# A change to a kernel

A Trainium2 kernel in Tile for eight cores. Each change is traced through the code before it is run; then its result is given, and at the end why.

## The inputs

From the reference program:

~~~python
kernel_name = 'mk_hybrid_d1_jaxref_r8_34913c'
~~~

The reference program's inputs, by name, type and shape, before any split over the cores:

~~~text
L0_attn_a_x: bfloat16 [16, 256, 128]
L0_attn_a_rms_w: bfloat16 [128]
L0_attn_a_in_W: bfloat16 [128, 512]
L0_attn_a_in_b: bfloat16 [512]
L0_attn_a_conv_w: bfloat16 [256, 4]
L0_attn_a_conv_b: bfloat16 [256]
L0_attn_a_A_log: bfloat16 [256, 16]
L0_attn_a_dbc_W: bfloat16 [256, 48]
L0_attn_a_dbc_b: bfloat16 [48]
L0_attn_a_dup_W: bfloat16 [16, 256]
L0_attn_a_dup_b: bfloat16 [256]
L0_attn_a_out_W: bfloat16 [256, 128]
L0_attn_a_out_b: bfloat16 [128]
L0_attn_b_W_in: bfloat16 [512, 128]
L0_attn_b_b_in: bfloat16 [512]
L0_attn_b_W_out: bfloat16 [128, 128]
L0_attn_b_b_out: bfloat16 [128]
L0_ffn_gate_w: bfloat16 [16, 128]
L0_ffn_expert_bias: bfloat16 [16]
L0_ffn_w_gate: bfloat16 [16, 128, 128]
L0_ffn_w_up: bfloat16 [16, 128, 128]
L0_ffn_w_down: bfloat16 [16, 128, 128]
L0_ffn_shared_gate_w: bfloat16 [128, 128]
L0_ffn_shared_up_w: bfloat16 [128, 128]
L0_ffn_shared_down_w: bfloat16 [128, 128]
~~~

## The kernel

This version passes the check below.

~~~python
import numpy as np
import ml_dtypes
import concourse.bass as bass
from concourse import mybir
BF = mybir.dt.bfloat16
F32 = mybir.dt.float32
HF = mybir.dt.float16
ALU = mybir.AluOpType
AF = mybir.ActivationFunctionType
AX = mybir.AxisListType.X
ET = mybir.EngineType
SILU, LNEXP, SQRT = "silu_and_others", "natural_log_exp_and_others", "sqrt_and_others"
def input_shard_spec():
    return {"L0_attn_a_x": (("core_a", "core_b", "hbm"), None, None)}
def kernel(tc, ins, outs):
    nc = tc.nc
    V, S, G, T, Q = nc.vector, nc.scalar, nc.gpsimd, nc.tensor, nc.sync
    bf = ml_dtypes.bfloat16
    NB, NT, E = 2, 256, 16
    x_in = ins["L0_attn_a_x"]
    out = outs[0]
    ident_d = nc.inline_tensor(np.eye(128, dtype=np.float32).astype(bf), name="ident_c")
    cst = tc.sbuf_pool(name="cst", bufs=1)
    wk = tc.sbuf_pool(name="wk", bufs=2)
    one = tc.sbuf_pool(name="one", bufs=1)
    pw = tc.psum_pool(name="pw", bufs=6)
    pa = tc.psum_pool(name="pa", bufs=2)
    with cst as cst, wk as wk, one as one, pw as pw, pa as pa, \
            tc.manual_schedule(engines={ET.Activation, ET.SP, ET.DVE, ET.Pool, ET.PE}), \
            nc.allow_low_precision("bf16 operands, fp32 accumulation"), \
            nc.allow_non_contiguous_dma(reason="small parameter loads"):
        x0s = []
        for b in range(NB):
            x0 = cst.tile([128, 2, 128], BF, name=f"x0_{b}")
            Q.dma_start(out=x0[:], in_=x_in[b, :, :].rearrange("(p c) d -> p c d", c=2))
            x0s.append(x0)
        ident = cst.tile([128, 128], BF, name="ident")
        S.dma_start(out=ident[:], in_=ident_d[:, :])
        inW = cst.tile([128, 512], BF, name="inW")
        S.dma_start(out=inW[:], in_=ins["L0_attn_a_in_W"][:, :])
        cwb = wk.tile([128, 256, 4], BF, name="cwb", tag="hc", bufs=4)
        S.dma_start(out=cwb[:], in_=ins["L0_attn_a_conv_w"][:, :].unsqueeze(0).to_broadcast([128, 256, 4]))
        def col(name, key, n):
            t = cst.tile([128, n], BF, name=name)
            Q.dma_start(out=t[:], in_=ins[key][:].rearrange("(n p) -> p n", p=128))
            return t
        rmsw_b = col("rmsw_b", "L0_attn_a_rms_w", 1)
        inb_b = col("inb_b", "L0_attn_a_in_b", 4)
        cvb_b = col("cvb_b", "L0_attn_a_conv_b", 2)
        cwn_b = cst.tile([128, 2, 4], BF, name="cwn_b")
        G.dma_start(out=cwn_b[:], in_=ins["L0_attn_a_conv_w"][:, :].rearrange("(h p) k -> p h k", p=128))
        dbcW = cst.tile([128, 2, 49], BF, name="dbcW")
        V.memset(dbcW[:], 0.0)
        dsrc = ins["L0_attn_a_dbc_W"][:, :].rearrange("(h p) n -> p h n", p=128)
        S.dma_start(out=dbcW[:, :, 0:16], in_=dsrc[:, :, 0:16])
        S.dma_start(out=dbcW[:, :, 17:49], in_=dsrc[:, :, 16:48])
        dbcb = cst.tile([49, 1], BF, name="dbcb")
        V.memset(dbcb[:], 1.0)
        Q.dma_start(out=dbcb[0:16, :], in_=ins["L0_attn_a_dbc_b"][0:16].rearrange("(n o) -> n o", o=1))
        Q.dma_start(out=dbcb[17:49, :], in_=ins["L0_attn_a_dbc_b"][16:48].rearrange("(n o) -> n o", o=1))
        dupW = cst.tile([17, 256], BF, name="dupW")
        S.dma_start(out=dupW[0:16, :], in_=ins["L0_attn_a_dup_W"][:, :])
        S.dma_start(out=dupW[16:17, :], in_=ins["L0_attn_a_dup_b"][:].rearrange("(o n) -> o n", o=1))
        alog = cst.tile([128, 2, 16], BF, name="alog")
        Q.dma_start(out=alog[:], in_=ins["L0_attn_a_A_log"][:, :].rearrange("(h p) n -> p h n", p=128))
        def bcrow(name, key, n, eng=Q):
            t = cst.tile([128, n], BF, name=name)
            eng.dma_start(out=t[:], in_=ins[key][:].unsqueeze(0).to_broadcast([128, n]))
            return t
        outb = bcrow("outb", "L0_attn_a_out_b", 128, S)
        outW = cst.tile([128, 2, 128], BF, name="outW")
        mhalf = cst.tile([128, 4], F32, name="mhalf")
        G.memset(mhalf[:], -0.5)
        ones1 = cst.tile([1, 128], BF, name="ones1")
        identh = cst.tile([128, 128], HF, name="identh")
        rmsw = cst.tile([128, 1], F32, name="rmsw")
        Wc = cst.tile([128, 4, 256], HF, name="Wc")
        inb = cst.tile([128, 4], F32, name="inb")
        cwn = cst.tile([128, 2, 4], F32, name="cwn")
        corr = cst.tile([128, 2, 3], F32, name="corr")
        x1b = cst.tile([128, 2], F32, name="x1b")
        dbcbf = cst.tile([49, 1], F32, name="dbcbf")
        negA = cst.tile([128, 2, 16], F32, name="negA")
        WT = {nm: cst.tile([128, 17, 128], BF, name=nm + "_T") for nm in ("w_gate", "w_up", "w_down")}
        WinT = cst.tile([128, 512], BF, name="WinT")
        WoT = cst.tile([128, 128], BF, name="WoT")
        gwT = cst.tile([128, 16], BF, name="gwT")
        eb2 = cst.tile([128, 16], F32, name="eb2")
        bin_r = cst.tile([1, 512], BF, name="bin_r")
        late = {}
        def late_loads():
            Q.dma_start(out=outW[:], in_=ins["L0_attn_a_out_W"][:, :].rearrange("(h p) n -> p h n", p=128))
            late["ebias"] = bcrow("ebias", "L0_ffn_expert_bias", 16)
            late["bout"] = bcrow("bout", "L0_attn_b_b_out", 128)
            Q.dma_start(out=bin_r[:], in_=ins["L0_attn_b_b_in"][:].rearrange("(o n) -> o n", o=1))
            Q.dma_start_transpose(out=gwT[:], in_=ins["L0_ffn_gate_w"][:, :])
            for nm in ("w_gate", "w_up", "w_down"):
                Q.dma_start_transpose(out=WT[nm][:, 16, :], in_=ins["L0_ffn_shared_" + nm[2:] + "_w"][:, :])
                Q.dma_start_transpose(out=WT[nm][:, 0:16, :].rearrange("d e i -> d (e i)"),
                                      in_=ins["L0_ffn_" + nm][:, :, :].rearrange("e i d -> (e i) d"))
            Q.dma_start_transpose(out=WinT[:], in_=ins["L0_attn_b_W_in"][:, :])
            Q.dma_start_transpose(out=WoT[:], in_=ins["L0_attn_b_W_out"][:, :])
        AF_ = cst.tile([128, 2, 2 * 16 * 32 + 2], BF, name="AQK")
        AQ = AF_[:, 0, 2:1026].rearrange("p (c h r) -> p c h r", c=2, h=16)
        AK = AF_[:, 1, 0:1024].rearrange("p (c h r) -> p c h r", c=2, h=16)
        Vgs = [cst.tile([128, 2, 16, 9], BF, name=f"Vg{b}") for b in range(NB)]
        class Ev:
            t = None
            def set(self, dt=0.0):
                self.t = now[0] + dt
        now = [0.0]
        free = {"V": 0.0, "A": 0.0, "P": 0.0, "T": 0.0}
        table = [None]
        streams = []
        def use_table(nm):
            if nm and table[0] != nm:
                S.preload_act_table_set(nm)
                table[0] = nm
        slots = {"bx": [0.0] * 3, "hc": [0.0] * 4, "adec": [0.0] * 6, "dist": [0.0] * 4}
        def piece(eng, dur, delay=0.0, ev=(), tab=None, need=None, pe=0.0, pr=None, shy=0.0):
            durs = dur if isinstance(dur, tuple) else (dur,)
            return (eng, durs, delay, tuple(ev), tab, need, pe, pr, shy)
        def release(nm):
            slots[nm].append(now[0])
        def fork(gen, prio, t=None):
            st = [prio, gen, now[0] if t is None else t, None]
            st[3] = next(gen, None)
            if st[3] is not None:
                streams.append(st)
        def streams_prio(prio):
            cur[0][0] = prio
        cur = [None]
        def pump():
            while streams:
                best = None
                for st in streams:
                    eng, durs, delay, evs, tab, need, pe, pr, shy = st[3]
                    if any(e.t is None for e in evs) or (need and not slots[need]):
                        continue
                    ready = max([st[2]] + [e.t for e in evs]) + delay
                    if need:
                        ready = max(ready, min(slots[need]))
                    pend = 0.0
                    if pe:
                        pend = max(ready, free["T"]) + pe
                        ready = max(ready, pend + 0.06)
                    opts = []
                    for e, d in zip(eng, durs):
                        b = max(ready, free[e])
                        sw = 0.0
                        if e == "A" and tab and table[0] != tab:
                            b = max(ready, free[e] + 1.3)
                            sw = 1.3
                        opts.append((b + d + (shy if e == "A" else 0.0), b, e, sw, b + d))
                    _, b, e, sw, end = min(opts)
                    if pr == 0 and sw:
                        continue
                    pr = st[0] if pr is None else pr
                    hold = ((1.0 if e == "A" else 0.5) * (end - b) + sw) * (pr - 1) if e != "T" else 0.7 * (pr - 1)
                    key = (round(b + hold, 2), pr, end)
                    if best is None or key < best[0]:
                        best = (key, st, b, end, e, pend)
                if best is None:
                    raise RuntimeError("no stream can go on")
                _, st, b, end, e, pend = best
                if st[3][5]:
                    slots[st[3][5]].remove(min(slots[st[3][5]]))
                if e == "A":
                    use_table(st[3][4])
                free[e] = end
                if pend:
                    free["T"] = pend
                now[0] = end
                st[2] = pend or end
                cur[0] = st
                try:
                    st[3] = st[1].send(e)
                except StopIteration:
                    streams.remove(st)
        def late_memsets():
            G.memset(ones1[:], 1.0)
            G.memset(AF_[:], 0.0)
            G.memset(AQ[:, :, :, 10:12], 1.0)
            G.memset(AK[:, :, :, 8:10], 0.25)
            for b in range(NB):
                G.memset(Vgs[b][:], 1.0)
        def ln_stats(x, nm, rows):
            st = wk.tile([128, 2, 6], F32, name="st" + nm)
            mv = wk.tile([128, 2, 2], F32, name="mv" + nm)
            for c in range(2):
                V.bn_stats(out=st[:, c, :], in_=x[:, c, :])
            for c in range(2):
                V.bn_aggr(out=mv[:, c, :], in_=st[:, c, :])
            n = len(rows)
            ve = wk.tile([128, 2, n], F32, name="ve" + nm)
            for i, (mu, ad) in enumerate(rows):
                V.tensor_scalar(out=ve[:, :, i:i + 1], in0=mv[:, :, 1:2], scalar1=mu, scalar2=ad, op0=ALU.mult, op1=ALU.add)
            rs = wk.tile([128, 2, n], F32, name="rs" + nm)
            G.tensor_tensor(out=rs[:].rearrange("p c n -> p (c n)"), in0=ve[:].rearrange("p c n -> p (c n)"),
                            in1=mhalf[:, 0:2 * n], op=ALU.pow)
            return mv, rs
        def normed(x, mv, rs, i, nm, dt=HF):
            t = wk.tile([128, 2, 128], dt, name=nm, bufs=1 if dt == F32 else 2)
            eng = G if dt == F32 else V
            for c in range(2):
                eng.tensor_scalar(out=t[:, c, :], in0=x[:, c, :], scalar1=mv[:, c, 0:1], scalar2=rs[:, c, i:i + 1],
                                op0=ALU.subtract, op1=ALU.mult)
            return t
        def transp2(src, nm):
            ps = pw.tile([128, 2, 128], HF, name="tps" + nm, tag="w")
            for c in range(2):
                T.transpose(out=ps[:, c, :], in_=src[:, c, :], identity=identh[:])
            return ps
        def pre_stats(b):
            x0 = x0s[b]
            e1, e2 = 1e-5, 1e-6
            mv, rs = ln_stats(x0, "A", [(1.0, e1), (1.0 + e2, e1 * e2)])
            hT = wk.tile([128, 3 + NT], HF, name="hT")
            V.memset(hT[:, 0:3], 0.0)
            return dict(b=b, x0=x0, mv=mv, rs=rs, hT=hT)
        def pre_h(m):
            h = normed(m["x0"], m["mv"], m["rs"], 1, "hA")
            m["tp"] = transp2(h, "A")
        def pre_hT(m):
            V.tensor_scalar(out=m["hT"][:, 3:].rearrange("m (p c) -> m c p", c=2), in0=m["tp"][:], scalar1=rmsw[:], scalar2=None, op0=ALU.mult)
        def wc(k):
            V.tensor_tensor(out=Wc[:, k, :], in0=inW[:, 0:256], in1=cwb[:, :, k], op=ALU.mult)
        def consts():
            G.tensor_copy(out=inb[:], in_=inb_b[:])
            G.tensor_tensor(out=cwn[:], in0=cwn_b[:], in1=inb[:, 0:2].unsqueeze(2).to_broadcast([128, 2, 4]), op=ALU.mult)
            G.tensor_copy(out=corr[:, :, 2:3], in_=cwn[:, :, 0:1])
            G.tensor_tensor(out=corr[:, :, 1:2], in0=corr[:, :, 2:3], in1=cwn[:, :, 1:2], op=ALU.add)
            G.tensor_tensor(out=corr[:, :, 0:1], in0=corr[:, :, 1:2], in1=cwn[:, :, 2:3], op=ALU.add)
            G.tensor_tensor(out=x1b[:].unsqueeze(2), in0=corr[:, :, 0:1], in1=cwn[:, :, 3:4], op=ALU.add)
            G.tensor_tensor(out=x1b[:], in0=x1b[:], in1=cvb_b[:], op=ALU.add)
            G.tensor_copy(out=dbcbf[:], in_=dbcb[:])
        def pre_px(m, hf):
            hT = m["hT"]
            if hf == 0:
                m["px"] = pw.tile([128, 2, NT], F32, name="px", tag="w")
            for k in range(4):
                T.matmul(out=m["px"][:, hf, :], lhsT=Wc[:, k, 128 * hf:128 * hf + 128], rhs=hT[:, k:k + NT], start=(k == 0), stop=(k == 3))
        def pre_x1(m):
            px = m["px"]
            for hf in range(2):
                V.tensor_tensor(out=px[:, hf, 0:3], in0=px[:, hf, 0:3], in1=corr[:, hf], op=ALU.subtract)
            pre_silu(m)
        def pre_silu(m):
            px = m["px"]
            x1 = m["x1"] = wk.tile([128, 2, NT], HF, name="x1T")
            for hf in range(2):
                S.activation(out=x1[:, hf, :], in_=px[:, hf, :], func=AF.Silu, bias=x1b[:, hf:hf + 1])
        def pre_dbc(m):
            b, x1 = m["b"], m["x1"]
            pd = pw.tile([49, NT], F32, name="pd", tag="w")
            for hf in range(2):
                T.matmul(out=pd[:], lhsT=dbcW[:, hf, :], rhs=x1[:, hf, :], start=(hf == 0), stop=(hf == 1))
            dbc = wk.tile([49, NT], HF, name="dbcT")
            V.tensor_scalar(out=dbc[:], in0=pd[:], scalar1=dbcbf[:], scalar2=None, op0=ALU.add)
            bcd = nc.dram_tensor(f"bcd{b}", [32, NT], HF)
            Q.dma_start(out=bcd[:, :], in_=dbc[17:49, :])
            m["BC"] = BC = []
            for i in range(2):
                t = wk.tile([128, 16, NT], HF, name=f"bc{i}", tag="bc", bufs=4)
                for z in range(0, 16, 4):
                    Q.dma_start(out=t[:, z:z + 4, :], in_=bcd[16 * i + z:16 * i + z + 4, :].unsqueeze(0).to_broadcast([128, 4, NT]))
                BC.append(t)
            pu = m["pu"] = pw.tile([128, 2, NT], F32, name="pu", tag="w")
            for hf in range(2):
                T.matmul(out=pu[:, hf, :], lhsT=dupW[:, 128 * hf:128 * hf + 128], rhs=dbc[0:17, :], start=True, stop=True)
        def pre_g(m):
            pg = m["pg"] = pw.tile([128, 2, NT], F32, name="pg", tag="w")
            for hf in range(2):
                T.matmul(out=pg[:, hf, :], lhsT=inW[:, 256 + 128 * hf:384 + 128 * hf], rhs=m["hT"][:, 3:], start=True, stop=True)
        def pre_sg(m):
            pg = m["pg"]
            sg = m["sg"] = wk.tile([128, 2, NT], HF, name="sgT")
            for hf in range(2):
                S.activation(out=sg[:, hf, :], in_=pg[:, hf, :], func=AF.Silu, bias=inb[:, 2 + hf:3 + hf])
        def pre_base(m):
            base = m["base"] = wk.tile([128, 2, 128], F32, name="baseA", tag="base", bufs=3)
            xn = normed(m["x0"], m["mv"], m["rs"], 0, "xnA", F32)
            G.tensor_tensor(out=base[:], in0=xn[:], in1=m["x0"][:], op=ALU.add)
            G.tensor_tensor(out=base[:], in0=base[:], in1=outb[:].unsqueeze(1).to_broadcast([128, 2, 128]), op=ALU.add)
        def sp_abs(m):
            m["ab"] = ab = wk.tile([128, 2, NT], F32, name="ab", tag="sq", bufs=1)
            for hf in range(2):
                S.activation(out=ab[:, hf], in_=m["pu"][:, hf], func=AF.Abs)
        def sp_log(m):
            ab = m["ab"]
            for hf in range(2):
                S.activation(out=ab[:, hf], in_=ab[:, hf], func=AF.Exp, scale=-1.0)
            for hf in range(2):
                S.activation(out=ab[:, hf], in_=ab[:, hf], func=AF.Ln, bias=1.0)
        def sp_dl(m):
            pu, ab = m["pu"], m["ab"]
            m["dl"] = dl = pw.tile([128, 2, NT], F32, name="dl", tag="w")
            m["dx"] = dx = wk.tile([128, 2, NT], HF, name="dx")
            for hf in range(2):
                V.scalar_tensor_tensor(out=dl[:, hf], in0=pu[:, hf], scalar=0.0, in1=ab[:, hf], op0=ALU.max, op1=ALU.add)
        def sp_dx(m):
            for hf in range(2):
                V.tensor_tensor(out=m["dx"][:, hf], in0=m["dl"][:, hf], in1=m["x1"][:, hf], op=ALU.mult)
        def mamba_exps(m, pr):
            for g in range(8):
                hf, q = divmod(g, 4)
                yield piece("A", 1.43, 0.1, [m["ev_dl"]], LNEXP, "adec")
                if aring:
                    a = m["a", g] = aring.pop(0)
                else:
                    a = m["a", g] = wk.tile([128, 4, NT], F32, name="adec", bufs=6)
                    G.memset(a[:, :, 0:1], 0.0)
                for n in range(4):
                    S.activation(out=a[:, n, 1:], in_=m["dl"][:, hf, 1:], func=AF.Exp,
                                 scale=negA[:, hf, 4 * q + n:4 * q + n + 1])
                m["ev_x", g].set()
        def mamba_bx(m, g):
            hf, q = divmod(g, 4)
            bx = m["bx", g] = wk.tile([128, 4, NT], HF, name="bx", bufs=3)
            V.tensor_tensor(out=bx[:], in0=m["BC"][0][:, 4 * q:4 * q + 4, :],
                            in1=m["dx"][:, hf, :].unsqueeze(1).to_broadcast([128, 4, NT]), op=ALU.mult)
        def mamba_hc(m, g):
            hf, q = divmod(g, 4)
            yield piece("V" if g == 7 else "P", 0.62 if g == 7 else 2.08, 0.13, (), None, "hc")
            bx = m["bx", g]
            hc = wk.tile([128, 4, NT], HF, name="hc", bufs=4)
            eng = V if g == 7 else G
            eng.tensor_tensor(out=hc[:], in0=bx[:], in1=m["BC"][1][:, 4 * q:4 * q + 4, :], op=ALU.mult)
            release("bx")
            yield piece("T", 0.7, 0.1 if g == 7 else 2.5 if m["b"] and g < 6 else 1.0, [m["ev_acc", g - 1]] if g else [])
            release("hc")
            for n in range(4):
                T.matmul(out=m["py"][:, hf, :], lhsT=identh[:], rhs=hc[:, n, :],
                         start=(q + n == 0), stop=(q == 3 and n == 3))
            m["ev_acc", g].set()
        def mamba(m, pr, ev_out, res):
            for g in range(8):
                for k in ("ev_x", "ev_acc"):
                    m.setdefault((k, g), Ev())
            m["ev_dl"] = Ev()
            fork(mamba_exps(m, pr), pr)
            if m["b"]:
                yield piece("V", 0.07, 0.0)
                V.tensor_tensor(out=m["px"][:, :, 0:3], in0=m["px"][:, :, 0:3], in1=corr[:], op=ALU.subtract)
                yield piece("A", 2.9, 0.1, [m0["ev_x", 3]], SILU)
                pre_silu(m)
                pre_sg(m0)
                pre_sg(m)
                yield piece("T", 0.5, -1.8)
                pre_dbc(m)
                m["ev_bc"].set(8.5)
                yield piece("A", 1.8, 0.5, (), LNEXP)
                sp_abs(m)
                sp_log(m)
                yield piece("V", 1.5)
            sp_dl(m)
            m["ev_dl"].set(-0.6)
            yield piece("V", 0.6)
            sp_dx(m)
            m["py"] = pa.tile([128, 2, NT], F32, name="py", tag="a")
            yg = m["yg"] = wk.tile([128, 2, NT], HF, name="yg")
            yield piece("V", 0.6, 0.0, [m["ev_bc"]], None, "bx")
            mamba_bx(m, 0)
            for g in range(8):
                if g < 7:
                    yield piece("V", 0.6, 0.0, (), None, "bx")
                    mamba_bx(m, g + 1)
                yield piece("V", 2.2, 0.1, [m["ev_x", g]])
                bx = m["bx", g]
                V.tensor_tensor_scan(out=bx[:].rearrange("p n t -> p (n t)"),
                                     data0=m["a", g][:].rearrange("p n t -> p (n t)"),
                                     data1=bx[:].rearrange("p n t -> p (n t)"),
                                     initial=0.0, op0=ALU.mult, op1=ALU.add)
                release("adec")
                fork(mamba_hc(m, g), pr)
                if g == 5:
                    yield piece("V", 0.34, 0.0, [m["ev_acc", 3]])
                    V.tensor_tensor(out=yg[:, 0, :], in0=m["py"][:, 0, :], in1=m["sg"][:, 0, :], op=ALU.mult)
            yield piece("V", 0.34, 0.5, [m["ev_acc", 7]])
            V.tensor_tensor(out=yg[:, 1, :], in0=m["py"][:, 1, :], in1=m["sg"][:, 1, :], op=ALU.mult)
            yield piece("T", 0.4, 0.1)
            po = pw.tile([128, 2, 128], F32, name="po", tag="w")
            for c in range(2):
                for hf in range(2):
                    T.matmul(out=po[:, c, :], lhsT=yg[:, hf, :].rearrange("d (p c) -> d c p", c=2)[:, c, :], rhs=outW[:, hf, :],
                             start=(hf == 0), stop=(hf == 1))
            yield piece("V", 0.34, 0.1)
            x1o = wk.tile([128, 2, 128], F32, name="xres", tag="xr", bufs=4)
            V.tensor_tensor(out=x1o[:], in0=po[:], in1=m["base"][:], op=ALU.add)
            res["x"] = x1o
            ev_out.set()
        def ln_emit(x, nm, rows, res):
            yield piece("V", 0.35 + 0.7, 0.13)
            st = wk.tile([128, 2, 6], F32, name="st" + nm)
            mv = wk.tile([128, 2, 2], F32, name="mv" + nm)
            for c in range(2):
                V.bn_stats(out=st[:, c, :], in_=x[:, c, :])
            for c in range(2):
                V.bn_aggr(out=mv[:, c, :], in_=st[:, c, :])
            n = len(rows)
            ve = wk.tile([128, 2, n], F32, name="ve" + nm)
            for i, (mu, ad) in enumerate(rows):
                V.tensor_scalar(out=ve[:, :, i:i + 1], in0=mv[:, :, 1:2], scalar1=mu, scalar2=ad, op0=ALU.mult, op1=ALU.add)
            yield piece("P", 0.33 + 0.33 * n, 0.1)
            rs = wk.tile([128, 2, n], F32, name="rs" + nm)
            G.tensor_tensor(out=rs[:].rearrange("p c n -> p (c n)"), in0=ve[:].rearrange("p c n -> p (c n)"),
                            in1=mhalf[:, 0:2 * n], op=ALU.pow)
            yield piece("V", 0.52, 0.1)
            xn = normed(x, mv, rs, n - 1, "xn" + nm)
            yield piece("T", 0.22, 0.1)
            ps = transp2(xn, nm)
            yield piece("V", 0.2, 0.1)
            xT = wk.tile([128, 256], HF, name="xT" + nm)
            V.tensor_copy(out=xT[:], in_=ps[:].rearrange("d c p -> d (c p)"))
            res.update(mv=mv, rs=rs, xT=xT)
        groups = [[16]] + [list(range(i, i + 2)) for i in range(0, 16, 2)]
        def ffn_mm(f, kind, w, prev):
            for gi, g in enumerate(groups):
                n = len(g)
                yield piece("T", 0.2 * n, 0.0, [f["ev_cb", 0] if f["late"] and kind == "pu" else f["ev_tanh"]] + ([f[prev, gi - 2]] if gi >= 2 else [])
                            + ([f["ev_pu", gi - 3]] if gi >= 3 and kind == "ph" and f["last"] and not f["late"] else []))
                ps = f[kind, gi] = pw.tile([128, 2, 256], F32, name=kind, tag="w")
                for i, e in enumerate(g):
                    T.matmul(out=ps[:, i, :], lhsT=WT[w][:, e, :], rhs=f["xT"][:], start=True, stop=True)
                f["ev_" + kind, gi].set(0.06)
        def ffn_gate(f, pr):
            sg = f["sg"] = wk.tile([128, 17, 256], HF, name="sgF")
            for gi, g in enumerate(groups):
                n = len(g)
                yield piece("A", 0.05 + 0.214 * n, 0.0, [f["ev_ph", gi]], SILU)
                S.activation(out=sg[:, g[0]:g[0] + n, :], in_=f["ph", gi][:, 0:n, :], func=AF.Silu)
                f["ev_g", gi].set()
            f["ev_gates"].set()
        def ffn_up(f, pr):
            b = f["b"]
            for gi, g in enumerate(groups):
                n = len(g)
                yield piece("V", 0.07 + 0.266 * n, 0.1, [f["ev_g", gi], f["ev_pu", gi]])
                if gi == 0:
                    t = f["t", 4] = wk.tile([128, 1, 256], HF, name="ttS", tag=f"ttS{b}", bufs=1)
                    o = 0
                else:
                    q, o = divmod(g[0], 4)
                    if o == 0:
                        f["t", q] = wk.tile([128, 4, 256], HF, name="ttF", tag=f"ttF{b}", bufs=4)
                    t = f["t", q]
                V.tensor_tensor(out=t[:, o:o + n, :], in0=f["pu", gi][:, 0:n, :], in1=f["sg"][:, g[0]:g[0] + n, :], op=ALU.mult)
                f["ev_u", gi].set()
                if gi == 0:
                    fork(ffn_down(f, 4), pr)
                elif o == 2:
                    fork(ffn_comb(f, q), pr - 0.1)
        def ffn_up_late(f, pr):
            b = f["b"]
            for gi, g in enumerate(groups):
                n = len(g)
                q, o = (4, 0) if gi == 0 else divmod(g[0], 4)
                yield piece("V", 0.07 + 0.266 * n, 0.1, [f["ev_pu", gi]] + ([f["ev_cb", q]] if gi else []))
                if o == 0:
                    f["t", q] = wk.tile([128, 1 if q == 4 else 4, 256], HF, name="ttF",
                                        tag=f"ttS{b}" if q == 4 else f"ttF{b}", bufs=1 if q == 4 else 4)
                t = f["t", q]
                if q == 4:
                    V.tensor_copy(out=t[:], in_=f["pu", gi][:, 0:1, :])
                else:
                    V.tensor_tensor(out=t[:, o:o + n, :], in0=f["pu", gi][:, 0:n, :], in1=f["cB"][:, g[0]:g[0] + n, :], op=ALU.mult)
                f["ev_u", gi].set()
                if q == 4 or o == 2:
                    fork(ffn_sg(f, q), 1.5)
        def ffn_sg(f, q):
            e = yield piece(f["ceng"] if q < 4 else "V", (0.6, 2.1) if q < 4 else 0.2, 0.13,
                            [f["ev_g", 0]] if q == 4 else [f["ev_g", 2 * q + 2]])
            t = f["t", q]
            eng = V if e == "V" else G
            g0, n = (16, 1) if q == 4 else (4 * q, 4)
            eng.tensor_tensor(out=t[:], in0=t[:], in1=f["sg"][:, g0:g0 + n, :], op=ALU.mult)
            yield from ffn_down(f, q)
        def ffn_down(f, q):
            yield piece("T", 0.7 if q < 4 else 0.2, 0.1 if f["nd"] == 4 else 1.0, [f["ev_d0"]] if q < 4 else [])
            if q == 4:
                f["py"] = pa.tile([128, 2, 128], F32, name="pyF", tag="a")
            f["nd"] += 1
            es = [16] if q == 4 else list(range(4 * q, 4 * q + 4))
            for i, e in enumerate(es):
                for c in range(2):
                    T.matmul(out=f["py"][:, c, :], lhsT=f["t", q][:, i, 128 * c:128 * c + 128], rhs=WT["w_down"][:, e, :],
                             start=(q == 4 and c == 0), stop=(f["nd"] == 5 and i == 3), skip_group_check=True)
            if q == 4:
                f["ev_d0"].set()
            if f["nd"] == 5:
                f["ev_d"].set()
        def ffn_comb(f, q):
            e = yield piece(f["ceng"], (0.6, 2.1)[:len(f["ceng"])], 0.13, [f["ev_cb", q]])
            t = f["t", q]
            eng = V if e == "V" else G
            eng.tensor_tensor(out=t[:], in0=t[:], in1=f["cB"][:, 4 * q:4 * q + 4, :], op=ALU.mult)
            yield from ffn_down(f, q)
        def ffn(x, b, li, last, pr, ev_out, res, ev_gate=None, ceng="V"):
            f = dict(b=b, ev_tanh=Ev(), ev_d0=Ev(), ev_d=Ev(), nd=0, ceng=ceng, last=last, late=ev_gate is not None, ev_gates=Ev() if last else res["ev_gates"])
            for gi in range(len(groups)):
                for k in ("ev_g", "ev_ph", "ev_pu", "ev_u"):
                    f[k, gi] = Ev()
            for q in range(4):
                f["ev_cb", q] = Ev()
            yield from ln_emit(x, "F", [(1.0, 1e-5)], f)
            xT = f["xT"]
            yield piece("T", 0.05, 0.1)
            pgt = pw.tile([128, 2, 16], F32, name="pgt", tag="w")
            for c in range(2):
                T.matmul(out=pgt[:, c, :], lhsT=xT[:, 128 * c:128 * c + 128], rhs=gwT[:], start=True, stop=True)
            yield piece("A", 0.1, 0.1, (), LNEXP if ev_gate else SILU, pr=0 if ev_gate else None)
            sc = wk.tile([128, 2, 16], F32, name="sc")
            if ev_gate:
                S.activation(out=sc[:], in_=pgt[:], func=AF.Exp, scale=-1.0)
                f["ev_tanh"] = ev_gate
            else:
                S.activation(out=sc[:], in_=pgt[:], func=AF.Tanh, scale=0.5)
                f["ev_tanh"].set()
            fork(ffn_mm(f, "ph", "w_gate", "ev_g"), 1 if ev_gate else pr)
            fork(ffn_mm(f, "pu", "w_up", "ev_u"), 1.5 if ev_gate else pr + 0.05)
            fork(ffn_gate(f, pr), 1 if ev_gate else pr)
            fork(ffn_up_late(f, pr) if ev_gate else ffn_up(f, pr), 1.5 if ev_gate else pr + 0.05)
            yield piece("V", 1.85, 0.15)
            if ev_gate:
                V.tensor_scalar(out=sc[:], in0=sc[:], scalar1=1.0, scalar2=None, op0=ALU.add)
                V.reciprocal(out=sc[:], in_=sc[:])
                V.tensor_scalar(out=sc[:], in0=sc[:], scalar1=2.0, scalar2=-1.0, op0=ALU.mult, op1=ALU.add)
            sel = wk.tile([128, 2, 16], F32, name="sel")
            V.tensor_tensor(out=sel[:], in0=sc[:], in1=eb2[:].unsqueeze(1).to_broadcast([128, 2, 16]), op=ALU.add)
            m8 = wk.tile([128, 2, 8], F32, name="m8")
            rep = wk.tile([128, 2, 16], F32, name="rep")
            V.tensor_scalar(out=sc[:], in0=sc[:], scalar1=1.0, scalar2=1e-9, op0=ALU.add, op1=ALU.max)
            for c in range(2):
                V.max(out=m8[:, c, :], in_=sel[:, c, :])
            for c in range(2):
                V.match_replace(out=rep[:, c, :], in_to_replace=m8[:, c, :], in_values=sel[:, c, :], imm_value=-3e38)
            V.scalar_tensor_tensor(out=sc[:], in0=rep[:], scalar=-1e38, in1=sc[:], op0=ALU.is_lt, op1=ALU.mult)
            sm = wk.tile([128, 2], F32, name="sm")
            V.reduce_sum(out=sm[:], in_=sc[:], axis=AX)
            V.reciprocal(out=sm[:], in_=sm[:])
            cb = wk.tile([128, 2, 16], HF, name="cb")
            V.scalar_tensor_tensor(out=cb[:], in0=sc[:], scalar=2.826, in1=sm[:].unsqueeze(2).to_broadcast([128, 2, 16]),
                                   op0=ALU.mult, op1=ALU.mult)
            yield piece("T", 0.22, 0.1)
            pc = pw.tile([16, 256], HF, name="pc", tag="w")
            for c in range(2):
                T.transpose(out=pc[:, 128 * c:128 * c + 128], in_=cb[:, c, :], identity=identh[:])
            yield piece("V", 0.2, 0.1)
            cT = wk.tile([16, 256], HF, name="cT")
            V.tensor_copy(out=cT[:], in_=pc[:])
            cd = nc.dram_tensor(f"cd{b}_{li}", [16, 256], HF)
            Q.dma_start(out=cd[:, :], in_=cT[:])
            cB = f["cB"] = wk.tile([128, 16, 256], HF, name="cB", tag="bc", bufs=4)
            for z in range(4):
                Q.dma_start(out=cB[:, 4 * z:4 * z + 4, :], in_=cd[4 * z:4 * z + 4, :].unsqueeze(0).to_broadcast([128, 4, 256]))
                f["ev_cb", z].set(5.4 + 0.8 * z)
            yield piece("V", 0.34, 0.1, [f["ev_d"]], pr=1.3 if f["late"] else 1)
            xo = wk.tile([128, 2, 128], BF if last else F32, name="xfin" if last else "xres2", tag="xfin" if last else "xr", bufs=2 if last else 4)
            V.tensor_tensor(out=xo[:], in0=f["py"][:], in1=x[:], op=ALU.add)
            res["x"] = xo
            ev_out.set()
        def attn_base(m, x):
            yield piece("P", 2.9, 0.0)
            X = normed(x, m["mv"], m["rs"], 0, "XB", F32)
            base = m["base"] = wk.tile([128, 2, 128], F32, name="baseB", tag="base", bufs=3)
            G.tensor_tensor(out=base[:], in0=X[:], in1=x[:], op=ALU.add)
            G.tensor_tensor(out=base[:], in0=base[:], in1=late["bout"][:].unsqueeze(1).to_broadcast([128, 2, 128]), op=ALU.add)
            m["ev_base"].set()
        def attn_bias(m):
            yield piece("T", 0.8, 0.5)
            m["pps"] = []
            for c in range(2):
                pp = pw.tile([128, 512], F32, name="pp", tag="w")
                T.matmul(out=pp[:], lhsT=ones1[:], rhs=bin_r[:], start=True, stop=False)
                m["pps"].append(pp)
            m["ev_pp"].set()
        def attn_vg(m, P4s, b):
            Vg = m["Vg"] = Vgs[b]
            Gt = m["Gt"] = wk.tile([128, 2, 16, 8], HF, name="Gt")
            for c in range(2):
                for dst, r in ((Vg[:, c, :, 0:8], 2), (Gt[:, c, :, :], 3)):
                    e = yield piece("AV", (0.17, 0.2), 0.0, shy=m["shy"])
                    if e == "A":
                        S.copy(out=dst, in_=P4s[c][:, :, r, :])
                    else:
                        V.tensor_copy(out=dst, in_=P4s[c][:, :, r, :])
        def attn_clamp(m):
            AT = m["AT"]
            for g in range(4):
                for j in range(4):
                    e = yield piece("AV", (0.48, 0.6), 0.0, [m["ev_AT"], m["ev_go"]], None, None if j else "dist", 0.36,
                                    shy=m["shy_c"](g))
                    if j == 0:
                        d = m["ds"][g] = wk.tile([128, 4, 2, 256], BF, name="dist", bufs=4)
                    ph = pw.tile([128, 2, 256], F32, name="psq", tag="w")
                    for kc in range(2):
                        T.matmul(out=ph[:, kc, :], lhsT=AT[1][32 * j:32 * j + 12, g, 128 * kc:128 * kc + 128],
                                 rhs=AT[0][32 * j:32 * j + 12, g, :], start=True, stop=True)
                    if e == "A":
                        S.activation(out=d[:, j, :, :], in_=ph[:], func=AF.Relu)
                    else:
                        V.tensor_scalar(out=d[:, j, :, :], in0=ph[:], scalar1=0.0, scalar2=None, op0=ALU.max)
                m["ev_c", g].set(0.2)
        def attn_av(m, g):
            yield piece("T", 0.5, 0.1)
            d, Vg = m["ds"][g], m["Vg"]
            for hd in range(4 * g, 4 * g + 4):
                for qc in range(2):
                    for kc in range(2):
                        T.matmul(out=m["pav"][:, qc, hd, :], lhsT=d[:, hd % 4, kc, 128 * qc:128 * qc + 128], rhs=Vg[:, kc, hd, :],
                                 start=(hd + qc + kc == 0), stop=(kc == 1), skip_group_check=True)
            release("dist")
            if g == 3:
                m["ev_av"].set()
        def attn(x, b, pr, ev_out, res, ev_sqrt, ev_lnexp, shy, shy_c):
            e1 = 1e-5
            m = dict(shy=shy, shy_c=shy_c, ev_AT=Ev(), ev_go=Ev(), ev_av=Ev(), ev_base=Ev(), ev_pp=Ev(), ds={})
            for g in range(4):
                m["ev_c", g] = Ev()
            fork(attn_bias(m), pr)
            yield from ln_emit(x, "B", [(1.0, e1), (1.0 + e1, e1 * e1)], m)
            xT = m["xT"]
            fork(attn_base(m, x), pr + 0.5)
            P4s = []
            yield piece("T", 0.8, 0.1, [m["ev_pp"]])
            for c in range(2):
                T.matmul(out=m["pps"][c][:], lhsT=xT[:, 128 * c:128 * c + 128], rhs=WinT[:], start=False, stop=True)
                P4s.append(m["pps"][c][:].rearrange("t (h r i) -> t h r i", h=16, r=4))
            for c in range(2):
                for i, (A_, sc_) in enumerate(((AQ, -2.0), (AK, 1.0))):
                    e = yield piece("AV", (0.17, 0.2), 0.1 if c + i == 0 else 0.0, shy=m["shy"])
                    if e == "A":
                        S.activation(out=A_[:, c, :, 0:8], in_=P4s[c][:, :, i, :], func=AF.Copy, scale=sc_)
                    else:
                        V.tensor_scalar(out=A_[:, c, :, 0:8], in0=P4s[c][:, :, i, :], scalar1=sc_, scalar2=None, op0=ALU.mult)
            fork(attn_vg(m, P4s, b), pr + 0.3)
            sq = wk.tile([128, 2, 32, 8], F32, name="sq", tag="sq", bufs=1)
            for i, A_ in enumerate((AQ, AK)):
                e = yield piece("AV", (0.31, 0.34), 0.0, shy=m["shy"])
                o = sq[:, i].rearrange("p (c h) r -> p c h r", c=2)
                if e == "A":
                    S.activation(out=o, in_=A_[:, :, :, 0:8], func=AF.Square)
                else:
                    V.tensor_tensor(out=o, in0=A_[:, :, :, 0:8], in1=A_[:, :, :, 0:8], op=ALU.mult)
            yield piece("V", 1.2, 0.1)
            s2 = wk.tile([128, 2, 32], F32, name="s2")
            V.reduce_sum(out=s2[:], in_=sq[:], axis=AX)
            hi = AF_[:, :, 0:1024].rearrange("p s (g r) -> p s g r", r=32)
            V.tensor_copy(out=hi[:, :, :, 10], in_=s2[:])
            V.tensor_tensor(out=hi[:, :, :, 11], in0=s2[:], in1=hi[:, :, :, 10], op=ALU.subtract)
            yield piece("T", 1.6, 0.1)
            pss = []
            for i, A_ in enumerate((AQ, AK)):
                ps = pw.tile([128, 4, 256], BF, name="psT", tag="w")
                for g in range(4):
                    for c in range(2):
                        T.transpose(out=ps[:, g, 128 * c:128 * c + 128],
                                    in_=A_[:, c, 4 * g:4 * g + 4, :].rearrange("p h r -> p (h r)"), identity=ident[:])
                pss.append(ps)
            AT = m["AT"] = []
            for i in range(2):
                e = yield piece("AV", (0.9, 0.6), 0.1 if i == 0 else -0.6, shy=m["shy"])
                t = wk.tile([128, 4, 256], BF, name=f"AT{i}", bufs=2)
                if e == "A":
                    S.copy(out=t[:], in_=pss[i][:])
                else:
                    V.tensor_copy(out=t[:], in_=pss[i][:])
                AT.append(t)
            m["ev_AT"].set(0.3)
            m["ev_go"].set()
            fork(attn_clamp(m), pr)
            for g in range(4):
                yield piece("A", 1.8, 0.1, [m["ev_c", g], ev_sqrt], SQRT, pr=1)
                S.activation(out=m["ds"][g][:], in_=m["ds"][g][:], func=AF.Sqrt)
            m["pav"] = pa.tile([128, 2, 16, 9], F32, name="pav", tag="a")
            for g0 in (0, 2):
                ls = []
                for g in (g0, g0 + 1):
                    yield piece("A", 1.8, 0.0, [ev_lnexp], LNEXP, pr=1)
                    l = wk.tile([128, 4, 2, 256], HF, name="lw")
                    S.activation(out=l[:], in_=m["ds"][g][:], func=AF.Ln, bias=1e-4)
                    ls.append(l)
                for g in (g0, g0 + 1):
                    yield piece("A", 1.8, 0.0, (), LNEXP, pr=1)
                    S.activation(out=m["ds"][g][:], in_=ls[g - g0][:], func=AF.Exp, scale=-2.0)
                    fork(attn_av(m, g), pr)
            res["ev_act"].set()
            yield piece("V", 1.5, 0.1, [m["ev_av"]])
            Gt, pav = m["Gt"], m["pav"]
            rd = wk.tile([128, 2, 16], F32, name="rd")
            V.tensor_scalar(out=rd[:], in0=pav[:, :, :, 8], scalar1=1e-4, scalar2=None, op0=ALU.add)
            V.reciprocal(out=rd[:], in_=rd[:])
            gr = wk.tile([128, 2, 16, 8], F32, name="gr", bufs=1)
            V.tensor_tensor(out=gr[:], in0=Gt[:], in1=rd[:].unsqueeze(3).to_broadcast([128, 2, 16, 8]), op=ALU.mult)
            O = wk.tile([128, 2, 16, 8], HF, name="O")
            V.tensor_tensor(out=O[:], in0=pav[:, :, :, 0:8], in1=gr[:], op=ALU.mult)
            yield piece("T", 0.22, 0.1)
            ps = pw.tile([128, 2, 128], HF, name="tpsO", tag="w")
            for c in range(2):
                T.transpose(out=ps[:, c, :], in_=O[:, c].rearrange("p h i -> p (h i)"), identity=identh[:])
            yield piece("V", 0.2, 0.1)
            OT = wk.tile([128, 2, 128], HF, name="OT")
            V.tensor_copy(out=OT[:], in_=ps[:])
            yield piece("T", 0.22, 0.1)
            po = pw.tile([128, 2, 128], F32, name="poB", tag="w")
            for c in range(2):
                T.matmul(out=po[:, c, :], lhsT=OT[:, c, :], rhs=WoT[:], start=True, stop=True)
            yield piece("V", 0.34, 0.1, [m["ev_base"]])
            xo = wk.tile([128, 2, 128], F32, name="xres3", tag="xr", bufs=4)
            V.tensor_tensor(out=xo[:], in0=po[:], in1=m["base"][:], op=ALU.add)
            res["x"] = xo
            ev_out.set()
        def gather(x, b):
            every = wk.tile([128, 8, 256], BF, name=f"every{b}", tag="adec", bufs=6)
            with tc.collective(replica_groups=[list(range(8))], shared_outs=[every[:]], sems=1) as cc:
                (recv,) = cc.sems
                cc.remote_dma_broadcast_einops(every[:], x[:].rearrange("p c d -> p (c d)"), remote_sem=recv, repeat="R p f -> S p R f")
                cc.wait_inc(recv, 16, acquire=[every[:]])
            o = out[:, :, :].rearrange("(r b) (p c) d -> b p r (c d)", b=2, c=2)
            Q.dma_start(out=o[b], in_=every[:])
        use_table(SILU)
        m0 = pre_stats(0)
        m1 = pre_stats(1)
        V.tensor_copy(out=identh[:], in_=ident[:])
        consts()
        aring = [wk.tile([128, 4, NT], F32, name="adec", bufs=6) for _ in range(6)]
        for a in aring:
            G.memset(a[:, :, 0:1], 0.0)
        late_memsets()
        pre_h(m0)
        V.tensor_copy(out=rmsw[:], in_=rmsw_b[:])
        wc(0)
        wc(1)
        pre_hT(m0)
        wc(2)
        wc(3)
        pre_px(m0, 0)
        pre_px(m0, 1)
        pre_x1(m0)
        use_table(LNEXP)
        S.activation(out=negA[:], in_=alog[:], func=AF.Exp)
        pre_h(m1)
        pre_dbc(m0)
        pre_hT(m1)
        sp_abs(m0)
        V.tensor_scalar(out=negA[:], in0=negA[:], scalar1=-1.0, scalar2=None, op0=ALU.mult)
        sp_log(m0)
        pre_px(m1, 0)
        pre_px(m1, 1)
        pre_g(m0)
        pre_g(m1)
        pre_base(m0)
        pre_base(m1)
        late_loads()
        m0["ev_bc"], m1["ev_bc"] = Ev(), Ev()
        m0["ev_bc"].t = 0.0
        m1["ev_x", 7] = Ev()
        free["P"] = 2.0
        R = [dict(ev_act=Ev(), ev_gates=Ev()), dict(ev_act=Ev(), ev_gates=Ev())]
        done = Ev()
        done.t = 0.0
        evs = {k: Ev() for k in ("m0", "m1", "f00", "f10", "a0", "a1", "f01", "f11")}
        def batch0():
            yield from mamba(m0, 1, evs["m0"], R[0])
            V.tensor_scalar(out=eb2[:], in0=late["ebias"][:], scalar1=2.0, scalar2=None, op0=ALU.mult)
            yield from ffn(R[0]["x"], 0, 0, False, 1, evs["f00"], R[0])
            streams_prio(2)
            yield from attn(R[0]["x"], 0, 2, evs["a0"], R[0], m1["ev_x", 7], R[1]["ev_gates"], -2.0, lambda g: -2.0)
            streams_prio(3)
            yield from ffn(R[0]["x"], 0, 1, True, 3, evs["f01"], R[0], R[1]["ev_act"], "V")
            yield piece("P", 3.5)
            gather(R[0]["x"], 0)
        def batch1():
            yield from mamba(m1, 2, evs["m1"], R[1])
            streams_prio(1)
            yield from ffn(R[1]["x"], 1, 0, False, 1, evs["f10"], R[1])
            yield from attn(R[1]["x"], 1, 1, evs["a1"], R[1], R[0]["ev_act"], done, 0.8, lambda g: 0.0 if R[0]["ev_act"].t is not None and g == 0 else 1.5)
            yield from ffn(R[1]["x"], 1, 1, True, 1, evs["f11"], R[1])
            yield piece("P", 3.5, 0.0, [evs["f01"]])
            gather(R[1]["x"], 1)
        fork(batch0(), 1, 0.0)
        fork(batch1(), 2, 0.0)
        pump()
~~~

## The check

Each version is built for the chip and then run in the instruction-level simulator with its race detector on. The run must end, and the outputs must be finite and agree with the reference within bounds. A version can fail by a data race, a semaphore race, a deadlock, NaN or inf, wrong values, a read of memory that it has not written, or a refusal by the build. The simulator fills memory that was never written with NaN and refuses most reads of bytes that still belong to an earlier tile. Tile gives a tile its slot at its first write; tiles of one tag take their slots in the order in which the code first writes them, while other ready work may be reordered; a deadlock over slots is found when the kernel is built.

## Change 1, to the kernel above

~~~diff
--- before.py
+++ after.py
@@ -240,11 +240,10 @@
                 m["px"] = pw.tile([128, 2, NT], F32, name="px", tag="w")
             for k in range(4):
                 T.matmul(out=m["px"][:, hf, :], lhsT=Wc[:, k, 128 * hf:128 * hf + 128], rhs=hT[:, k:k + NT], start=(k == 0), stop=(k == 3))
-        def pre_x1(m):
+        def pre_x1(m, hf):
             px = m["px"]
-            for hf in range(2):
-                V.tensor_tensor(out=px[:, hf, 0:3], in0=px[:, hf, 0:3], in1=corr[:, hf], op=ALU.subtract)
-            pre_silu(m)
+            V.tensor_tensor(out=px[:, hf, 0:3], in0=px[:, hf, 0:3], in1=corr[:, hf], op=ALU.subtract)
+            S.activation(out=m["x1"][:, hf, :], in_=px[:, hf, :], func=AF.Silu, bias=x1b[:, hf:hf + 1])
         def pre_silu(m):
             px = m["px"]
             x1 = m["x1"] = wk.tile([128, 2, NT], HF, name="x1T")
@@ -259,15 +258,22 @@
             V.tensor_scalar(out=dbc[:], in0=pd[:], scalar1=dbcbf[:], scalar2=None, op0=ALU.add)
             bcd = nc.dram_tensor(f"bcd{b}", [32, NT], HF)
             Q.dma_start(out=bcd[:, :], in_=dbc[17:49, :])
-            m["BC"] = BC = []
-            for i in range(2):
-                t = wk.tile([128, 16, NT], HF, name=f"bc{i}", tag="bc", bufs=4)
-                for z in range(0, 16, 4):
-                    Q.dma_start(out=t[:, z:z + 4, :], in_=bcd[16 * i + z:16 * i + z + 4, :].unsqueeze(0).to_broadcast([128, 4, NT]))
-                BC.append(t)
+            m["BC"] = BC = [wk.tile([128, 16, NT], HF, name=f"bc{i}", tag="bc", bufs=4) for i in range(2)]
+            first = [(0, 4), (1, 0), (0, 8), (1, 4), (0, 12), (1, 8), (1, 12), (0, 0)] if b == 0 else \
+                [(i, z) for i in range(2) for z in range(0, 16, 4)]
+            for i, z in first:
+                Q.dma_start(out=BC[i][:, z:z + 4, :], in_=bcd[16 * i + z:16 * i + z + 4, :].unsqueeze(0).to_broadcast([128, 4, NT]))
             pu = m["pu"] = pw.tile([128, 2, NT], F32, name="pu", tag="w")
             for hf in range(2):
                 T.matmul(out=pu[:, hf, :], lhsT=dupW[:, 128 * hf:128 * hf + 128], rhs=dbc[0:17, :], start=True, stop=True)
+            if b == 0:
+                m["pB"] = []
+                for z in range(2):
+                    pB = (pw if z == 0 else pa).tile([128, 2, NT], F32, name="pB", tag="w" if z == 0 else "a")
+                    for n in range(2):
+                        T.matmul(out=pB[:, n, :], lhsT=identh[0:49, 17 + 2 * z + n:18 + 2 * z + n].to_broadcast([49, 128]),
+                                 rhs=dbc[:], start=True, stop=True)
+                    m["pB"].append(pB)
         def pre_g(m):
             pg = m["pg"] = pw.tile([128, 2, NT], F32, name="pg", tag="w")
             for hf in range(2):
@@ -317,6 +323,11 @@
         def mamba_bx(m, g):
             hf, q = divmod(g, 4)
             bx = m["bx", g] = wk.tile([128, 4, NT], HF, name="bx", bufs=3)
+            if g == 0 and m["b"] == 0:
+                for z in range(2):
+                    V.tensor_tensor(out=bx[:, 2 * z:2 * z + 2, :], in0=m["pB"][z][:],
+                                    in1=m["dx"][:, hf, :].unsqueeze(1).to_broadcast([128, 2, NT]), op=ALU.mult)
+                return
             V.tensor_tensor(out=bx[:], in0=m["BC"][0][:, 4 * q:4 * q + 4, :],
                             in1=m["dx"][:, hf, :].unsqueeze(1).to_broadcast([128, 4, NT]), op=ALU.mult)
         def mamba_hc(m, g):
@@ -355,7 +366,7 @@
                 yield piece("V", 1.5)
             sp_dl(m)
             m["ev_dl"].set(-0.6)
-            yield piece("V", 0.6)
+            yield piece("V", 0.6, 0.3)
             sp_dx(m)
             m["py"] = pa.tile([128, 2, NT], F32, name="py", tag="a")
             yg = m["yg"] = wk.tile([128, 2, NT], HF, name="yg")
@@ -734,9 +745,10 @@
         pre_hT(m0)
         wc(2)
         wc(3)
-        pre_px(m0, 0)
-        pre_px(m0, 1)
-        pre_x1(m0)
+        m0["x1"] = wk.tile([128, 2, NT], HF, name="x1T")
+        for hf in range(2):
+            pre_px(m0, hf)
+            pre_x1(m0, hf)
         use_table(LNEXP)
         S.activation(out=negA[:], in_=alog[:], func=AF.Exp)
         pre_h(m1)
~~~

### Trace

1. Hunks in order.
 - `pre_x1(m, hf)`: one half per call. It touches `px` (PSUM, `pw` tag "w"), `corr`, `x1b` and `m["x1"]`, and no longer calls `pre_silu`.
 - `pre_dbc`: both `bc` tiles are made first, and the eight broadcast DMAs follow the list `first`. For b == 0, two `pB` tiles [128, 2, 256] F32 are added, one in `pw` tag "w" and one in `pa` tag "a", with four matmuls from `identh` and `dbc`.
 - `mamba_bx`: for batch 0 and g == 0, two multiplies from `pB` replace the one from `BC[0]`.
 - `mamba`: the piece before `sp_dx` gains a delay of 0.3.
 - Prologue: `m0["x1"]` is allocated there, then `pre_px` and `pre_x1` alternate by half.

2. New names in the `x1` path. `pre_x1` writes `m["x1"][:, hf, :]`, and `m0["x1"] = wk.tile([128, 2, NT], HF, name="x1T")` precedes it. Trip hf=0 writes half 0 and trip hf=1 writes half 1, so `pre_dbc` reads both halves written. Batch 1 never calls `pre_x1`. Its mamba does its own subtract and calls `pre_silu(m)`, which still allocates. That makes two `x1T` tiles in a pool of two buffers, as before. The nested functions all bind their own `hf`, so the loop name at kernel level captures nothing.

3. Does the second half's matmul disturb the first in the shared bank? `px` is 2 × 256 × 4 = 2048 bytes, one bank. Emission is PE half 0, DVE subtract on half 0, ACT Silu of half 0, PE half 1 with `start=(k == 0)`, DVE, ACT. The Trainium skill's PSUM page says that `first_mm` clears the written bits of the whole bank but not the data. Half 0 finished accumulating at k=3, so nothing later needs its bits. PE writing half 1 while ACT reads half 0 would be a bank collision. Tile orders any two engines on one bank of a tile, so the PE waits for the ACT read. That costs time only.

4. DMA list for b == 0: (0,4),(1,0),(0,8),(1,4),(0,12),(1,8),(1,12),(0,0). For i=0 the z values are 4, 8, 12, 0, and for i=1 they are 0, 4, 8, 12, so all eight blocks are covered once. Each uses source rows `16 * i + z` and destination `z:z + 4`, so contents are unchanged. First writes take `bc0` and then `bc1`, the order of the tile calls, so the four slots of "bc" are handed out as before. The late block (0,0) is read at g=4 (hf=1, q=0) by the general branch, and Tile carries that dependency.

5. Are the `pB` matmuls legal and right? `lhsT` is `identh[0:49, 17 + 2*z + n : 18 + 2*z + n]` broadcast to [49, 128], and `rhs` is `dbc[:]`, [49, 256]. Both are fp16 in SBUF starting at partition 0, contracting over 49. The column starts 34 bytes into the row, a multiple of two. The broadcast is a zero step in a free dimension with dim 0 stepping one row, which satisfies the rule that partitions come from dim 0 alone.
 The output is 256 fp32 columns on 128 partitions, half a bank. Every output row m holds dbc[17 + 2z + n]. For (z, n) = (0,0), (0,1), (1,0), (1,1) the rows are 17, 18, 19, 20. The DRAM copy takes `dbc[17:49]`, so these are B rows 0 to 3, which is what `BC[0][:, 0:4]` holds. The products with 0 and 1 are exact in fp32. All 49 rows of `dbc` are written by the `tensor_scalar` from `pd`, whose 49 rows are all matmul output. `identh` is copied in full before `pre_h(m0)`.

6. The two groups in one `pB` bank each have start and stop, and run in sequence on PE. The second start clears bits of finished data, which is harmless. The new multiply reads `pB` from PSUM and `dx` from SBUF: one PSUM tensor input, which VectorE may take. Output `bx[:, 2*z:2*z+2, :]` for z=0 and 1 fills all four rows before the scan.

7. `pw` slots, six of them. First writes on "w": tps(m0) 1, px0 2, tps(m1) 3, pd0 4, pu0 5, pB0 6, px1 7, pg0 8, pg1 9, dl0 10. px1, pg0, pg1 and dl0 need the slots of tiles 1 to 4. Those are released by `pre_hT(m0)`, the Silu on px0, `pre_hT(m1)` and the `dbc` add, all emitted earlier. Live at dl0: pu0, pB0, px1, pg0, pg1, dl0, exactly six. Could a seventh come before pB0 is read? The next "w" tile is pd for batch 1. It follows `pre_silu(m)`, `pre_sg(m0)` and `pre_sg(m)`, which free px1, pg0 and pg1, and `sp_dl` has freed pu0. No shortage arises.

8. `pa` slots, two. pB1 is written first, py0 second. py1 needs a release, and pB1 is last read in `mamba_bx(m0, 0)`. That V work depends on `dx` and `pB` only, with no link to py1. py0's first write comes in `mamba_hc` for g=0 and takes the free second slot. No cycle.

9. The 0.3 delay shifts the emission order. After `sp_dl`, batch 0's V piece is ready at 0.3. Batch 1's subtract is ready at 0.0 with hold about 0.035, so it is emitted first. Then the first exps, ready at 0.1, are emitted ahead of `sp_dx`, and `sp_dx` at 0.3 follows.
 Is any input missing? The subtract needs px1's matmuls, emitted in the prologue. The exps need `dl`, written by `sp_dl` before the yield. `sp_dx` reads the same `dl` bank as the exps, and Tile serialises the two engines. The exps need `negA` and an `aring` tile, neither of which waits on `dx`. Batch 1's ACT piece still waits for `m0["ev_x", 3]`, after the fourth exps. `mamba_bx(m0, 0)` has `ev_bc` at 0.0 and a free "bx" entry, so it follows soon.

10. Later order: the V stream of batch 0 moves by a few tenths in the pump's model. The ffn and attention streams keep their event gates, such as `f[prev, gi - 2]`, which bound the live `ph` and `pu` tiles to two each. Whether some pair of later pieces swaps into a slot cycle cannot be settled by hand over the whole pump. No gate or count was changed, and a slot shortage on PE would still need the releasing reader to sit behind the blocked write. This remains a small risk.

11. Weighing: numbers, coverage, operand rules and slot counts all close. The riskiest new access is `pB`, held in the sixth `pw` slot through dl0. It closes because pd of batch 1 comes only after `pre_silu(m)`, `pre_sg(m0)` and `pre_sg(m)` have freed three banks and `mamba_bx` releases `pB` independently. The residue is a reordered schedule and acceptance of a zero-step stationary operand. The forecast is a pass.

Verdict before the run: it passes the check (chance of passing: 82 in 100).

### Result

The version passed the check.

## Why change 1 passed

A near version deadlocked:

~~~text
concourse.bass_interp.DeadlockException: Deadlock detected!
Tile dl_332 (needed by I-334, InstTensorScalarPtr from kernel.py::306) is waiting for a slot of tag 'w' of pool 'pw' (bufs=6); all of that tag's slots are held by pB_275, pB_278, pg_299, pg_302, pu_272, px_290.
If the tiles on a line above must be live at the same time, raise bufs= for their tag or give some of them another tag.
Core 0, ins I-335, InstTensorScalarPtr from kernel.py::306 deadlocked waiting for instruction I-334, InstTensorScalarPtr from kernel.py::306 to complete in instruction I-335
[cut]
~~~

From that version to this one:

~~~diff
--- before.py
+++ after.py
@@ -270,5 +270,5 @@
                 m["pB"] = []
                 for z in range(2):
-                    pB = pw.tile([128, 2, NT], F32, name="pB", tag="w")
+                    pB = (pw if z == 0 else pa).tile([128, 2, NT], F32, name="pB", tag="w" if z == 0 else "a")
                     for n in range(2):
                         T.matmul(out=pB[:, n, :], lhsT=identh[0:49, 17 + 2 * z + n:18 + 2 * z + n].to_broadcast([49, 128]),
~~~

The place most likely to break is the six-slot tag "w" of `pw` at the first write of batch 0's `dl`. At that point px, pg and pg (one per batch), pu and the first pB of the changed prologue each still have a read to come (`pu` has been read by `sp_abs`, but `sp_dl` reads it again), so five slots are held and `dl` takes the sixth. The line that keeps it so is `pB = (pw if z == 0 else pa).tile(..., tag="w" if z == 0 else "a")`, which sends the second pB to `pa`.

The near version took both from `pw`. Its message lists exactly the six holders: pB_275, pB_278, pg_299, pg_302, pu_272, px_290. None can be released first: `pu` is read by the same `sp_dl` instructions that write `dl`; pB is multiplied by `dx`, which needs `dl`; px and the pg tiles are read by batch 1's pieces, and its Silu work is emitted only once `m0["ev_x", 3]` is set, so in the order that `tc.manual_schedule` fixes on ACT it stands behind exps that read `dl`.

In `pa`, with two slots, pB1 takes one and py of batch 0 the other; pB1 is read in `mamba_bx(m, 0)`, which needs no later `pa` tile. The deciding rule, that a tile gets its slot at its first write and waits while all slots of its tag are held, comes from the check's description and the message.

The trace in hindsight. Step 7 decided it: its count "pu0, pB0, px1, pg0, pg1, dl0, exactly six" is the near version's list with `dl` in place of the second pB. Step 8 closed the move to `pa`. The numbers in steps 4 and 5 recount: eight blocks, dbc rows 17 to 20, 49 rows of contraction.



Step 10 left the later emission order unsettled and called it a small risk; the pass settles that for this build and simulation, along with the builder's acceptance of the zero-step stationary operand weighed in step 11. Neither has been run on a chip.

To carry over. When a change adds PSUM tiles that stay unread until a value computed from a later tile of the same tag, list every tile live at that later tile's first write and compare the count with `bufs`; do the same for the pool that takes the overflow.
